# A change to a kernel

A Trainium2 kernel in raw Bass. Each change is traced through the code before it is run; then its result is given, and at the end why.

## The inputs

From the reference program:

~~~python
kernel_name = 'mk_decoder_preln_d4_seqx_r8_3357f6'
~~~

The reference program's inputs, by name, type and shape:

~~~text
x: float32 [8, 128, 128]
ctx_1024: float32 [8, 128, 128]
mask_BxSxS2_bf0: bool [8, 128, 128]
L0_attn_Wq: float32 [128, 1024]
L0_attn_Wkv: float32 [128, 64]
L0_attn_null_kv: float32 [64]
L0_attn_Wout: float32 [1024, 128]
L0_xattn_Wk: float32 [128, 128]
L0_xattn_bk: float32 [128]
L0_xattn_Wq: float32 [128, 128]
L0_xattn_bq: float32 [128]
L0_xattn_Wv: float32 [128, 128]
L0_xattn_bv: float32 [128]
L0_xattn_W1: float32 [128, 512]
L0_xattn_b1: float32 [512]
L0_xattn_W2: float32 [512, 128]
L0_xattn_b2: float32 [128]
L0_ffn_w_gate: float32 [512, 128]
L0_ffn_w_up: float32 [512, 128]
L0_ffn_w_down: float32 [128, 512]
L1_attn_in_proj_w: float32 [644, 128]
L1_attn_conv_w: float32 [384, 4]
L1_attn_conv_b: float32 [384]
L1_attn_init_states: float32 [4, 64, 64]
L1_attn_dt_bias: float32 [4]
L1_attn_A_log: float32 [4]
L1_attn_D: float32 [4]
L1_attn_norm_w: float32 [256]
L1_attn_out_proj_w: float32 [128, 256]
L1_xattn_wq_w: float32 [128, 128]
L1_xattn_wq_b: float32 [128]
L1_xattn_wk_w: float32 [128, 128]
L1_xattn_wk_b: float32 [128]
L1_xattn_wv_w: float32 [128, 128]
L1_xattn_wv_b: float32 [128]
L1_xattn_wo_w: float32 [128, 128]
L1_xattn_wo_b: float32 [128]
L1_ffn_router_scale: float32 [128]
L1_ffn_router_w: float32 [128, 8]
L1_ffn_gating_w: float32 [8, 2, 256, 128]
L1_ffn_linear_w: float32 [8, 256, 128]
L1_ffn_per_expert_scale: float32 [8]
L2_attn_Wq: float32 [128, 768]
L2_attn_Wk: float32 [128, 768]
L2_attn_Wv: float32 [128, 1536]
L2_attn_Wg: float32 [128, 1536]
L2_attn_Wo: float32 [1536, 128]
L2_attn_conv_q: float32 [768, 4]
L2_attn_conv_k: float32 [768, 4]
L2_attn_conv_v: float32 [1536, 4]
L2_attn_Wgk: float32 [128, 12]
L2_attn_Wb: float32 [128, 12]
L2_attn_b_b: float32 [12]
L2_attn_A_log: float32 [12]
L2_attn_dt_bias: float32 [12]
L2_attn_g_norm_weight: float32 [128]
L2_xattn_w_q: float32 [128, 128]
L2_xattn_b_q: float32 [128]
L2_xattn_w_k: float32 [128, 128]
L2_xattn_b_k: float32 [128]
L2_xattn_w_v: float32 [128, 128]
L2_xattn_b_v: float32 [128]
L2_xattn_w_o: float32 [128, 128]
L2_xattn_b_o: float32 [128]
L2_ffn_router_w: float32 [64, 128]
L2_ffn_correction_bias: float32 [64]
L2_ffn_up_w: float32 [64, 128, 64]
L2_ffn_down_w: float32 [64, 64, 128]
L2_ffn_shared_up_w: float32 [128, 256]
L2_ffn_shared_down_w: float32 [256, 128]
L3_attn_w_r: float32 [128, 128]
L3_attn_w_k: float32 [128, 128]
L3_attn_w_v: float32 [128, 128]
L3_attn_w_g: float32 [128, 128]
L3_attn_w_o: float32 [128, 128]
L3_attn_time_maa_k: float32 [128]
L3_attn_time_maa_v: float32 [128]
L3_attn_time_maa_r: float32 [128]
L3_attn_time_maa_g: float32 [128]
L3_attn_time_decay: float32 [16]
L3_attn_time_faaaa: float32 [16]
L3_attn_ln_g: float32 [128]
L3_attn_ln_b: float32 [128]
L3_xattn_Wq: float32 [128, 128]
L3_xattn_Wk: float32 [128, 128]
L3_xattn_Wv: float32 [128, 128]
L3_xattn_Wo: float32 [128, 128]
L3_ffn_W1: float32 [8, 128, 512]
L3_ffn_b1: float32 [8, 512]
L3_ffn_W2: float32 [8, 512, 128]
L3_ffn_b2: float32 [8, 128]
L3_ffn_Wr: float32 [128, 8]
L3_ffn_br: float32 [8]
~~~

## The kernel

This version passes the check below. Parts that the changes do not touch are left out, as marked.

~~~python
import numpy as np
import concourse.bass as bass
from concourse import mybir
F32 = mybir.dt.float32
BF16 = mybir.dt.bfloat16
U8 = mybir.dt.uint8
ALU = mybir.AluOpType
ACT = mybir.ActivationFunctionType
X = mybir.AxisListType.X
B, T, D = 8, 128, 128
H, HD = 16, 8
TOK = B * T
# ... lines 13 to 51 left out
        at, rows, cols = self.places[name]
# ... lines 53 to 55 left out
def bc(ap, axis, n):
    a = ap.unsqueeze(axis)
    shape = list(a.shape)
    shape[axis] = n
    return a.to_broadcast(shape)
# ... lines 61 to 172 left out
def multi_query_attention(nc, g, w, st):
    NH, DH, Q = 16, 64, 4
# ... lines 175 to 889 left out
    ternary, rows = TernaryWeights(nc, g, st), QuantisedRows(nc, g, st)
# ... lines 891 to 1141 left out
class GroupedRouter:
    E, G, SCALE = 64, 8, 2.5
    def __init__(self, nc, g, w, st):
# ... lines 1145 to 1147 left out
        self.score, self.biased, self.chosen, self.rest = (st.sb(s, [T, B, E]) for s in ("score", "biased", "chosen", "rest"))
# ... lines 1149 to 1169 left out
    def score_groups(self, dve, half):
        nc, G = self.nc, self.G
        score, biased, chosen, rest = (self.of(t, half) for t in (self.score, self.biased, self.chosen, self.rest))
        top1, top2, count = (self.by_group(t, half) for t in (self.top1, self.top2, self.count))
        g_biased, g_chosen, g_rest = (self.groups(t, half) for t in (self.biased, self.chosen, self.rest))
# ... lines 1175 to 1205 left out
    def choose_experts(self, dve, half):
        nc = self.nc
        biased, rest, best = (self.of(t, half) for t in (self.biased, self.rest, self.best))
# ... lines 1209 to 1211 left out
        for b in range(4):
            nc.vector.match_replace(rest[:, b, :], best[:, b, :], biased[:, b, :], NEG)
        dve.drain()
    def weigh_experts(self, dve, half):
        nc = self.nc
        score, chosen, rest, combine = (self.of(t, half) for t in (self.score, self.chosen, self.rest, self.combine))
        total = self.total[:, 4 * half:4 * half + 4]
        nc.vector.tensor_scalar(chosen, rest, NEG, None, ALU.is_equal)
# ... lines 1220 to 1502 left out
    rows, shift = g.bias_rows, st.sb("shift", [128, E * TILES])
# ... lines 1504 to 1598 left out
    rows = QuantisedRows(nc, g, st)
# ... lines 1600 to 2128 left out
def state_space(nc, g, w, st):
    norm, ahead = Norm(nc, g, st), Norm(nc, g, st, ahead=True)
    NH, DH, DS, TAPS = 4, 64, 64, 4
# ... lines 2132 to 2134 left out
    rows = (128, 128, DS, DS)
# ... lines 2136 to 2146 left out
    names = ("gain_turned", "gain_kept", "proj", "tapped", "convolved", "silu_done", "z_made", "z_kept", "dt_made", "dt_read",
             "abs_ready", "e_ready", "u_ready", "log_ready", "rate_ready", "a_ready", "skip_ready", "staged", "products",
             "decay_ready", "pairs", "summed", "gated", "squared", "rms_ready", "y_turned", "yT_kept", "made", "added")
    (gain_turned, gain_kept, proj, tapped, convolved, silu_done, z_made, z_kept, dt_made, dt_read,
     abs_ready, e_ready, u_ready, log_ready, rate_ready, a_ready, skip_ready, staged, products,
# ... lines 2152 to 2163 left out
    with nc.Block() as block:
# ... lines 2165 to 2168 left out
        def _(pool):
            def stage_decays(n):
                after(pool, products, n - 1)
# ... lines 2172 to 2197 left out
        def _(pe):
# ... lines 2199 to 2213 left out
            def mix(n):
# ... lines 2215 to 2230 left out
                last.then_inc(products, 1)
# ... lines 2232 to 2294 left out
        def _(act):
# ... lines 2296 to 2308 left out
            def exp_decays(n):
                u = n % 2
                act.wait_ge(products, n + 1)
# ... lines 2312 to 2352 left out
        def _(dve):
# ... lines 2354 to 2365 left out
            def weigh_pairs(n):
                u = n % 2
                dve.wait_ge(products, n + 1)
# ... lines 2369 to 2378 left out
                u = n % 2
                if n == 0:
                    dve.wait_ge(z_kept, 4)
                dve.wait_ge(summed, n + 1)
                nc.vector.tensor_tensor(heads(base[:, u, :]), heads(ysum[u][:, 0:DI]), bc(decay0[:, n, :], 2, DH), ALU.mult)
                dve.drain()
                nc.vector.tensor_tensor(base[:, u, :], base[:, u, :], ysum[u][:, DI:2 * DI], ALU.add)
                dve.drain()
                after(dve, y_turned, n - 1)
                after(dve, squared, n - 1)
                nc.vector.tensor_tensor(y[:, u, :], base[:, u, :], z[:, n, :], ALU.mult).then_inc(gated, 1)
            def add(n):
                dve.wait_ge(made, n + 1)
                dve.wait_ge(rms_ready, n + 1)
                nc.vector.scalar_tensor_tensor(g.x[:, n, :], out[:, 0:D], rstd[:, n:n + 1], g.x[:, n, :], ALU.mult,
                                               ALU.add).then_inc(added, 1)
            norm.take_moments(dve, 0)
            norm.take_moments(dve, 1)
            norm.scale(dve, 0)
            norm.scale(dve, 1)
            dve.wait_ge(w.loaded, 16)
            dve.wait_ge(gain_kept, 1)
            for j in range(2):
                nc.vector.tensor_scalar(w["w_out"][:, j * D:(j + 1) * D], w["w_out"][:, j * D:(j + 1) * D], gain[:, j:j + 1],
                                        None, ALU.mult)
            dve.wait_ge(dt_made, 1)
            nc.vector.tensor_tensor(dt[:], rows_of(bank[7][:, 0:B * NH], B), bc(w["dt_bias"], 1, B), ALU.add).then_inc(dt_read, 1)
            dve.drain()
            nc.vector.scalar_tensor_tensor(e[:], dt[:], -1.0, dt[:], ALU.mult, ALU.max).then_inc(abs_ready, 1)
            dve.drain()
            nc.vector.tensor_scalar(dt[:], dt[:], 0.0, None, ALU.max)
            dve.wait_ge(e_ready, 1)
            nc.vector.tensor_scalar(u1[:], e[:], 1.0, None, ALU.add).then_inc(u_ready, 1)
            convolve(0)
            dve.wait_ge(log_ready, 1)
            softplus_tail(nc, dve, e[:], u1[:], log_u[:], fix[:])
            dve.drain()
            nc.vector.tensor_tensor(dt[:], dt[:], e[:], ALU.add)
            dve.drain()
            dve.wait_ge(rate_ready, 1)
            nc.vector.scalar_tensor_tensor(a[:], dt[:], -1.0, bc(rate[:], 1, B), ALU.mult, ALU.mult).then_inc(a_ready, 1)
            for m in range(1, 6):
                convolve(m)
            dve.wait_ge(g.tables.loaded, 16)
            for s in range(B + 3):
                if s < B:
                    weigh_pairs(s)
                if s == 0:
                    convolve(6)
                if 3 <= s:
                    add(s - 3)
                if 1 <= s <= B:
                    gate(s - 1)
                if s == 1:
                    convolve(7)
                if s == B - 1:
                    dve.drain()
                    ahead.take_moments(dve, 0)
                if s == B:
                    norm.await_turned(dve, 1)
                    ahead.scale(dve, 0)
    g.norm_scaled, g.norm_kept = 1, 1
def delta_rule(nc, g, w, st):
    norm, ahead = Norm(nc, g, st), Norm(nc, g, st, ahead=True)
    NH, DK, DV, TAPS, G, NB = 12, 64, 128, 4, 4, 32
    GROUPS = NH // G
    ORDER = (2, 3, 0, 1, 4, 5, 6, 7)
    FIRST = (2, 3, 4, 0, 1, 5, 6, 7)
    bank, banks = g.bank, g.banks
    TILES = [M for M in range(8 * GROUPS) if M < 8 or M % 8 < 4]
    pool_tiles = [M for M in TILES if (M == 2 or M >= 8)]
    dve_tiles = [M for M in TILES if M not in pool_tiles]
    rate, beta, e, u1, log_u, fix = (st.sb(x, [T, B, NH]) for x in ("rate", "beta", "e", "u1", "log_u", "fix"))
    a_rate = st.sb("a_rate", [T, NH])
    c = g.region_a[:, 0:8 * TOK].rearrange("p (m b t) -> p m b t", m=8, b=B)
    spare, at = g.region_b[:, w.tile.shape[1]:], 0
    def from_spare(cols):
        nonlocal at
        at += cols
        return spare[:, at - cols:at]
# ... lines 2459 to 2465 stand in the diff
    rk, coef, unscale, qeps = (st.sb(x, [T, B, G]) for x in ("rk", "coef", "unscale", "qeps"))
    norms, norms_T = st.sb("norms", [T, 4, B, 2]), st.sb("norms_T", [128, 2 * T])
    pick = st.sb("pick", [128, 4, NB])
    AT, PT, R = (st.sb(x, [T, B, G, T]) for x in ("AT", "PT", "R"))
    solve = g.banks[:, 6:8, :].rearrange("p a (t s) -> p (a t) s", s=NB)
    blocks = st.sb("blocks", [128, NB, NB])
    later, dec, mcoef = (st.sb(x, [T, 2, G, T]) for x in ("later", "dec", "mcoef"))
    own_taps = st.sb("own_taps", [128, 3, B, T])
    ssum, rstd = st.sb("ssum", [T, 2, G]), st.sb("rstd", [T, 2, G])
    joined = blocks[:].rearrange("p t s -> p (t s)").rearrange("p (b h s) -> p b h s", b=B, h=G)
    z, yT = later[:, 0, :, :], later[:, 1, :, :]
    osq, y = dec[:, 0, :, :], dec[:, 1, :, :]
    carried = mcoef[:, 0, :, :].rearrange("p h (u s) -> p u h s", u=2)
    names = ("wo_scaled", "made", "beta_in", "beta_kept", "abs_ready", "e_ready", "u_ready", "log_ready", "rates_ready",
# ... lines 2480 to 2486 stand in the diff
    (wo_scaled, made, beta_in, beta_kept, abs_ready, e_ready, u_ready, log_ready, rates_ready,
# ... lines 2488 to 2494 stand in the diff
    def place_of(M):
        return FIRST[M] if M < 8 else ORDER[M % 8]
    def weights_of(M):
        hg, m = M // 8, place_of(M)
        name, j = ("q", 2 * hg + m) if m < 2 else ("k", 2 * hg + m - 2) if m < 4 else ("v", G * hg + m - 4)
        return w["w" + name][:, j * 128:(j + 1) * 128], w["conv_" + name][:, j * TAPS:(j + 1) * TAPS]
    def tile_of(M):
        return c[:, place_of(M), :, :]
    def pair_at(M):
        m = M % 8
        return 2 * (m % 3) if M < 8 else 2 * (m % 2)
    def nth(M):
        return TILES.index(M) + 1
    def value_half(hg, H):
        return c[:, 4 + H // 2, 4 * (H % 2):4 * (H % 2) + 4, :]
    def value_weights(hg, H):
        j = G * hg + H // 2
        return w["wv"][:, j * 128:(j + 1) * 128], w["conv_v"][:, j * TAPS:(j + 1) * TAPS]
    def projected(M):
        return banks[:, pair_at(M):pair_at(M) + 2, :].rearrange("p a (b t) -> p (a b) t", t=T)
    def tap_scratch(M, i):
        if pool_tiles.index(M) % 2 == 0:
            return own_taps[:, i, :, :]
        return (later, dec, mcoef)[i][:].rearrange("p u h t -> p (u h) t")
    def first_squares(m):
        return PT[:, 2 * m:2 * m + 2, :, :].rearrange("p b h t -> p (b h t)")
    def flat(bk):
        return rows_of(bk, G)
    def after(engine, sem, value):
        if value > 0:
            engine.wait_ge(sem, value)
    def tile_read(engine, M):
        engine.wait_ge(tapped, nth(M))
        if M in dve_tiles:
            engine.wait_ge(convolved, dve_tiles.index(M) + 1)
    def tile_done(engine, M):
        if M in dve_tiles:
            engine.wait_ge(convolved, dve_tiles.index(M) + 1)
        else:
            engine.wait_ge(pooled, pool_tiles.index(M) + 1)
    bank_y, bank_out, bank_carry, bank_norm, bank_rates = bank[0], bank[2:5], bank[1], bank[7], bank[6]
    bank_gate, bank_half = bank[4:6], bank[5:7]
    banks_keys = (banks[:, 0:2, :], banks[:, 2:4, :])
    bank_seg, bank_values, bank_join = bank[4:6], bank[6:8], bank[4:6]
    def out_of(k):
        return bank_out[k % B % 3]
    BLOCKS = [slice(NB * b, NB * b + NB) for b in range(4)]
    with nc.Block() as block:
        @block.sync
        def _(sp):
            start_loads(sp, st.loads, [])
        @block.gpsimd
        def _(pool):
            def add_taps(M):
                pool.wait_ge(tapped, nth(M))
                for i in range(3):
                    s = TAPS - 1 - i
                    if i > 0:
                        pool.drain()
                    last = nc.gpsimd.tensor_tensor(tile_of(M)[:, :, s:T], tile_of(M)[:, :, s:T],
                                                   tap_scratch(M, i)[:, :, 0:T - s], ALU.add)
                last.then_inc(pooled, 1)
            def square_tile(M, out):
                pool.wait_ge(silu_ready, nth(M))
                if M >= 8:
                    after(pool, normed, 4 * (M // 8) + M % 8)
                    after(pool, blocks_taken, M // 8)
                tile = tile_of(M).rearrange("p b t -> p (b t)")
                nc.gpsimd.tensor_tensor(out, tile, tile, ALU.mult).then_inc(squared, 1)
            def key_norms(hg, part):
                pool.wait_ge(k_norms_in, hg + 1)
                at = slice(2 * part, 2 * part + 2)
                nc.gpsimd.tensor_tensor(rk[:, at, :], rk[:, at, :], power[:, at, :], ALU.pow).then_inc(rk_ready, 1)
            def stage_decays(k):
                n, u = k % B, k % 2
                heads = slice(G * (k // B), G * (k // B) + G)
                after(pool, seg_made, k - 1)
                if n == 0:
                    pool.wait_ge(rates_ready, 1)
                    after(pool, o_made, k)
# ... lines 2575 to 2595 left out
            nc.gpsimd.memset(half_inverse[0:NB, :, :, NB:64], 0.0).then_inc(zeros_set, 1)
# ... lines 2597 to 2627 left out
        def _(pe):
# ... lines 2629 to 2645 left out
            def project_values(hg, H):
# ... lines 2647 to 2649 left out
                elif H == 1:
                    pe.wait_ge(upper_ready, 4 * hg)
# ... lines 2652 to 2669 left out
            def tile_norms(hg, m):
                if m == 0:
                    pe.wait_ge(pick_set, 1)
                    after(pe, upper_ready, 4 * hg)
# ... lines 2674 to 2676 left out
                for j in range(4):
                    squares = sq if hg else first_squares(m)
                    last = nc.tensor.matmul(bank_norm[BLOCKS[j], 0:2 * T], pick[:, ORDER[m], :], squares[:, 256 * j:256 * j + 256],
# ... lines 2680 to 2716 left out
            def turn_values(k):
# ... lines 2718 to 2726 left out
                after(pe, r_ready, k - 1)
                for h in range(G):
                    last = nc.tensor.transpose(bank_values[u][:, h * DV:(h + 1) * DV], c[:, 4 + h, n, :], g.ident)
                last.then_inc(values_made, 1)
            def join(hg, half):
                if half == 0:
                    pe.wait_ge(lower_ready, hg + 1)
                    pe.wait_ge(gate_kept, B * hg + B)
                for i in range(16):
                    n, h = 4 * half + i // G, i % G
                    q = G * n + h
                    for b in (0, 2):
                        last = nc.tensor.matmul(bank_join[half][BLOCKS[b + 1], NB * i:NB * i + NB],
                                                AT[BLOCKS[b], n, h, BLOCKS[b + 1]], lower_c[BLOCKS[b], :, q],
                                                start=True, stop=True)
                last.then_inc(join_made, 1)
            def corners(hg, half):
                if half == 0:
                    pe.wait_ge(upper_ready, 4 * hg + 2)
                pe.wait_ge(join_kept, 2 * hg + half + 1)
                pe.wait_ge(join_kept_too, 2 * hg + half + 1)
                for i in range(16):
                    n, h = 4 * half + i // G, i % G
                    q = G * n + h
                    for b in (0, 2):
                        last = nc.tensor.matmul(bank_join[half][BLOCKS[b], NB * i:NB * i + NB], joined[BLOCKS[b + 1], n, h, :],
                                                AT[BLOCKS[b + 1], n, h, BLOCKS[b + 1]], start=True, stop=True)
                last.then_inc(corner_made, 1)
                for i in range(16):
                    n, h = 4 * half + i // G, i % G
                    last = nc.tensor.matmul(bank_join[half][BLOCKS[1], NB * i:NB * i + NB], AT[BLOCKS[1], n, h, BLOCKS[1]],
                                            joined[BLOCKS[1], n, h, :], start=True, stop=True)
                last.then_inc(low_made, 1)
            def carry_beside_far_corner(k, carries, corners):
# ... lines 2761 to 2769 left out
                if corners:
                    m = n - 1 if carries else B - 1
                    if m == 0:
                        pe.wait_ge(upper_ready, 4 * hg + 4)
# ... lines 2774 to 2843 left out
                        project(first + B + j)
                    make_gate(first + 2 * j)
                    make_gate(first + 2 * j + 1)
                join(hg, 0)
                join(hg, 1)
                corners(hg, 0)
                corners(hg, 1)
                for s in range(B + 3):
                    k = first + s
                    if s <= B:
                        carry_beside_far_corner(k if s < B else k - 1, s < B, s > 0)
                    if s >= 3:
                        turn_outputs(k - 3)
                    if more and s < B:
                        project_values(hg + 1, s)
                    if 1 <= s <= B:
                        solve_values(k - 1)
                    if more and s in (0, 1, 4, 5):
                        tile_norms(hg + 1, (0, 1, None, None, 2, 3)[s])
                    if more and s in (2, 6):
                        turn_norms(hg + 1, s // 4)
                    if s >= 3:
                        project_out(k - 3)
                    if 1 <= s <= B:
                        outputs(k - 1)
                    if more and s == B + 1:
                        keys(first + B)
                        decays(first + B)
                        turn_values(first + B)
                    if not more and s == B:
                        ahead.turn(pe, 0, bank[5])
        @block.scalar
        def _(act):
            def scale_taps(M):
                hg, m = M // 8, M % 8
                act.wait_ge(proj, nth(M))
                if hg > 0:
                    act.wait_ge(keys_made, B * hg)
                taps = weights_of(M)[1]
                if M in pool_tiles:
                    j = pool_tiles.index(M)
                    after(act, pooled, j - 1)
                    if j % 2 == 1:
                        after(act, p_ready, B * hg)
                    for i in range(3):
                        nc.scalar.activation(tap_scratch(M, i), projected(M), ACT.Copy, scale=taps[:, i:i + 1])
                nc.scalar.activation(tile_of(M), projected(M), ACT.Copy, scale=taps[:, 3:4]).then_inc(tapped, 1)
            def scale_values_tap(hg, H):
                act.wait_ge(v_proj, 8 * (hg - 1) + H + 1)
                if H == 0:
                    act.wait_ge(values_made, B * hg)
                nc.scalar.activation(value_half(hg, H), rows_of(bank_half[H % 2], 4), ACT.Copy,
                                     scale=value_weights(hg, H)[1][:, 3:4]).then_inc(v_tapped, 1)
            def silu_values(hg, H):
                act.wait_ge(v_convolved, 8 * (hg - 1) + H + 1)
                tile = value_half(hg, H)
                nc.scalar.activation(tile, tile, ACT.Silu).then_inc(v_ready, 1)
            def silu(M):
                tile_done(act, M)
                tile = tile_of(M)
                nc.scalar.activation(tile, tile, ACT.Silu).then_inc(silu_ready, 1)
            def keep_norms_T(hg, r):
                act.wait_ge(normed, 4 * hg + 2 * r + 2)
                after(act, norms_turned, 2 * hg + r)
                nc.scalar.activation(norms_T[:], bank_norm[:, 0:2 * T], ACT.Copy).then_inc(norms_T_kept, 1)
            def keep_gate(k):
                n = k % B
                act.wait_ge(gate_made, k + 1)
                after(act, gated, B * (k // B))
                nc.scalar.activation(gate[:, n, :], bank_gate[n % 2], ACT.Silu).then_inc(gate_kept, 1)
            def exp_decays(k):
                n, u = k % B, k % 2
                act.wait_ge(seg_made, k + 1)
                nc.scalar.activation(bank_seg[u], bank_seg[u], ACT.Exp).then_inc(dec_ready, 1)
            def keep_blocks(k):
                n = k % B
                act.wait_ge(a_ready, k + 1)
                if n == 0 and k > 0:
                    act.wait_ge(normed, 4 * (k // B) + 4)
                for b in (0, 1):
# ... lines 2924 to 2929 stand in the diff
                if n == 0:
                    act.wait_ge(coef_ready, k // B + 1)
                    after(act, y_made, k)
                for h in range(G):
                    last = nc.scalar.activation(R[:, n, h, :], bank_values[u][:, h * DV:(h + 1) * DV], ACT.Copy,
                                                scale=unscale[:, n, h:h + 1])
# ... lines 2936 to 2941 stand in the diff
                act.wait_ge(lower_ready, hg + 1)
                after(act, carry_made, B * hg)
                nc.scalar.activation(half_inverse[BLOCKS[b], :, :, BLOCKS[b]].rearrange("p b h s -> p (b h) s"),
                                     lower_c[BLOCKS[b], :, :].rearrange("p s q -> p q s"), ACT.Copy).then_inc(lower_kept, 1)
            def keep_corners(hg, half):
                act.wait_ge(corner_made, 2 * hg + half + 1)
                for b in (0, 2):
                    last = nc.scalar.activation(AT[BLOCKS[b], 4 * half:4 * half + 4, :, BLOCKS[b + 1]].rearrange("p b h t -> p (b h) t"),
                                                rows_of(bank_join[half][BLOCKS[b], :], 16), ACT.Copy)
                last.then_inc(corner_kept, 1)
            def keep_carry(k):
                act.wait_ge(carry_made, k + 1)
                if k % B == 0 and k // B + 1 < GROUPS:
                    act.wait_ge(pooled, pool_tiles.index(k + B + 3) + 1)
                after(act, far_made, k - 1)
                nc.scalar.activation(carried[64:128, k % 2, :, :], rows_of(bank_carry[64:128, 0:256], G), ACT.Copy).then_inc(carry_kept, 1)
            def keep_far(k):
                act.wait_ge(far_made, k + 1)
                nc.scalar.activation(AT[0:64, k % B, :, 64:128], rows_of(bank_carry[0:64, 0:256], G), ACT.Copy).then_inc(far_kept, 1)
            def keep_z(k):
                act.wait_ge(y_made, k + 1)
                after(act, o_made, k)
                nc.scalar.activation(z, flat(bank_y), ACT.Copy).then_inc(z_kept, 1)
            def square(k):
                act.wait_ge(o_made, k + 1)
                after(act, var_ready, k)
                nc.scalar.activation(osq, flat(out_of(k)), ACT.Square).then_inc(squares_ready, 1)
            def keep_yT(k):
                act.wait_ge(o_turned, k + 1)
                after(act, out_made, k)
                nc.scalar.activation(yT, flat(out_of(k)), ACT.Copy).then_inc(yT_kept, 1)
            act.wait_ge(w.loaded, 16)
            nc.scalar.activation(a_rate[:], w["a_log"], ACT.Exp)
            norm.keep(act, 0, bank[6])
            norm.keep(act, 1, bank[7])
            scale_taps(0)
            scale_taps(1)
            scale_taps(2)
            scale_taps(3)
            act.wait_ge(abs_ready, 1)
            nc.scalar.activation(e[:], e[:], ACT.Exp, scale=-1.0).then_inc(e_ready, 1)
            nc.scalar.activation(beta[:], beta[:], ACT.Exp, scale=-1.0).then_inc(beta_kept, 1)
            scale_taps(4)
            scale_taps(5)
            act.wait_ge(u_ready, 1)
            nc.scalar.activation(log_u[:], u1[:], ACT.Ln).then_inc(log_ready, 1)
            silu(0)
            silu(1)
            silu(2)
            silu(3)
            scale_taps(6)
            keep_norms_T(0, 0)
            silu(4)
            scale_taps(7)
            silu(5)
            silu(6)
            silu(7)
            exp_decays(0)
            scale_values(0)
            keep_norms_T(0, 1)
            for hg in range(GROUPS):
                first, more = B * hg, hg + 1 < GROUPS
                for k in range(first + 1, first + B):
                    exp_decays(k)
# ... lines 3006 to 3011 stand in the diff
                    keep_gate(first + 2 * j)
                    keep_gate(first + 2 * j + 1)
# ... lines 3014 to 3022 stand in the diff
                    k = first + s
                    if 1 <= s <= B:
                        keep_far(k - 1)
                    if s >= 3:
                        keep_yT(k - 3)
                    if s < B:
                        keep_carry(k)
                    if more and s == 0:
                        silu(first + B + 3)
                    if more and s < B:
                        scale_values_tap(hg + 1, s)
                    if 1 <= s <= B:
                        keep_z(k - 1)
                    if more and s in (2, 6):
                        keep_norms_T(hg + 1, s // 4)
                    if more and 2 <= s <= B + 1:
                        silu_values(hg + 1, s - 2)
                    if 1 <= s <= B:
                        square(k - 1)
                    if more and s == B + 1:
                        exp_decays(first + B)
                        scale_values(first + B)
                    if not more and s == B:
                        ahead.keep(act, 0, bank[5])
        @block.vector
        def _(dve):
            def tap(M, i):
                s = TAPS - 1 - i
                tile, taps = tile_of(M)[:, :, s:T], weights_of(M)[1]
                if i == 0:
                    dve.wait_ge(tapped, M + 1)
                else:
                    dve.drain()
                last = nc.vector.scalar_tensor_tensor(tile, projected(M)[:, :, 0:T - s], taps[:, i:i + 1], tile,
                                                      ALU.mult, ALU.add)
                if i == TAPS - 2:
                    last.then_inc(convolved, 1)
            def tap_values(hg, H, i):
                s = TAPS - 1 - i
                tile, taps = value_half(hg, H)[:, :, s:T], value_weights(hg, H)[1]
                if i == 0:
                    dve.wait_ge(v_tapped, 8 * (hg - 1) + H + 1)
                else:
                    dve.drain()
                last = nc.vector.scalar_tensor_tensor(tile, rows_of(bank_half[H % 2], 4)[:, :, 0:T - s], taps[:, i:i + 1], tile,
                                                      ALU.mult, ALU.add)
                if i == TAPS - 2:
                    last.then_inc(v_convolved, 1)
            def keep_norms(hg, r):
                dve.wait_ge(norms_turned, 2 * hg + r + 1)
                tiles = slice(2 - 2 * r, 4 - 2 * r)
                for s in range(2):
                    at = (2 + s) * T
                    last = nc.vector.tensor_copy(norms[:, tiles, s::2, :].rearrange("p i j e -> p j i e"),
                                                 bank_norm[:, at:at + T].rearrange("p (j i e) -> p j i e", j=4, e=2)[:, :, tiles, :])
                last.then_inc(norms_kept, 1)
            def key_norms(hg):
                dve.drain()
                after(dve, a_ready, B * hg)
                after(dve, r_ready, B * hg)
                for j in range(2):
                    last = nc.vector.tensor_scalar(rk[:, :, 2 * j:2 * j + 2], norms[:, 2 + j, :, :], 1e-6, None, ALU.add)
                    nc.vector.tensor_scalar(unscale[:, :, 2 * j:2 * j + 2], norms[:, 2 + j, :, :], 1e-6, -1.0, ALU.add, ALU.mult)
                last.then_inc(k_norms_in, 1)
            def coefficients(hg):
                heads = slice(hg * G, hg * G + G)
                dve.drain()
                dve.wait_ge(rk_ready, 4 * hg + 4)
                after(dve, mcoef_ready, B * hg)
                nc.vector.tensor_tensor(coef[:], rk[:], beta[:, :, heads], ALU.mult)
                nc.vector.tensor_tensor(unscale[:], unscale[:], rk[:], ALU.mult)
                dve.drain()
                nc.vector.scalar_tensor_tensor(coef[:], coef[:], -1.0, rk[:], ALU.mult, ALU.mult).then_inc(coef_ready, 1)
            def query_norms():
                dve.drain()
                for j in range(2):
                    nc.vector.tensor_scalar(qeps[:, :, 2 * j:2 * j + 2], norms[:, j, :, :], 1e-6, 1e-5 * DK, ALU.add, ALU.mult)
            def scale_decays(k):
                u = k % 2
                dve.wait_ge(dec_ready, k + 1)
                dve.wait_ge(mcoef_ready, k + 1)
                if k % B == 0:
                    after(dve, var_ready, k)
                if k % B == 1:
                    after(dve, o_turned, k - 1)
                nc.vector.tensor_tensor(dec[:, u, :, :], flat(bank_seg[u]), mcoef[:, u, :, :], ALU.mult).then_inc(scaled, 1)
            def by_parity(t):
                return t.rearrange("p (j e) t -> p e j t", e=2)
            def decayed(k, half):
                return banks_keys[k % 2].rearrange("p e (j x t) -> p e j x t", j=2, x=2)[:, :, :, half, :]
            def decayed_keys(k):
                n, u = k % B, k % 2
                dve.drain()
                dve.wait_ge(keys_made, k + 1)
                if n == 0:
                    after(dve, y_made, k)
                    after(dve, o_made, k)
                nc.vector.tensor_tensor(by_parity(AT[:, n, :, :]), decayed(k, 1), by_parity(dec[:, u, :, :]),
                                        ALU.mult).then_inc(a_ready, 1)
                if k in (0, 4):
                    dve.wait_ge(normed, 2 + k // 2)
                nc.vector.tensor_tensor(by_parity(PT[:, n, :, :]), decayed(k, 0), by_parity(dec[:, u, :, :]),
                                        ALU.mult)
                if n == 0 and k > 0:
                    dve.wait_ge(normed, 4 * (k // B) + 4)
                for b in (2, 3):
                    for_pairs = blocks_in[BLOCKS[b], :, G * n:G * n + G].rearrange("p t (j e) -> p e j t", e=2)
                    last = nc.vector.tensor_tensor(for_pairs, decayed(k, 1)[BLOCKS[b], :, :, BLOCKS[b]],
                                                   by_parity(dec[BLOCKS[b], u, :, BLOCKS[b]]), ALU.mult)
                last.then_inc(p_ready, 1)
            def invert_blocks(hg):
                dve.drain()
                dve.wait_ge(blocks_act, B * (hg + 1))
# ... lines 3136 to 3159 stand in the diff
                dve.wait_ge(low_made, 2 * hg + half + 1)
                after(dve, carry_made, B * hg)
                nc.vector.tensor_copy(half_inverse[BLOCKS[1], 4 * half:4 * half + 4, :, 0:NB].rearrange("p b h s -> p (b h) s"),
                                      rows_of(bank_join[half][BLOCKS[1], :], 16)).then_inc(low_kept, 1)
            def square_sums(k):
                n, u = k % B, k % 2
                dve.wait_ge(squares_ready, k + 1)
                after(dve, rstd_ready, k - 1)
                nc.vector.tensor_reduce(ssum[:, u, :], osq, X, ALU.add)
                dve.drain()
                nc.vector.scalar_tensor_tensor(ssum[:, u, :], ssum[:, u, :], 1.0 / DV, qeps[:, n, :], ALU.mult,
                                               ALU.add).then_inc(var_ready, 1)
            def gate_outputs(k):
                n, u = k % B, k % 2
                dve.wait_ge(rstd_ready, k + 1)
                after(dve, o_turned, k)
                for h in range(G):
                    last = nc.vector.scalar_tensor_tensor(y[:, h, :], out_of(k)[:, h * DV:(h + 1) * DV], rstd[:, u, h:h + 1],
                                                          gate[:, n, h * DV:(h + 1) * DV], ALU.mult, ALU.mult)
                last.then_inc(gated, 1)
            def add_outputs(k):
                n = k % B
                dve.wait_ge(out_made, k + 1)
                nc.vector.tensor_tensor(g.x[:, n, :], g.x[:, n, :], out_of(k)[:, 0:D], ALU.add).then_inc(added, 1)
            def read_rates():
                dve.wait_ge(made, 2)
                nc.vector.tensor_tensor(rate[:], rows_of(bank_rates[:, 0:B * NH], B), bc(w["dt_bias"], 1, B), ALU.add)
                nc.vector.tensor_tensor(beta[:], rows_of(bank_rates[:, B * NH:2 * B * NH], B), bc(w["b_b"], 1, B),
                                        ALU.add).then_inc(beta_in, 1)
                dve.drain()
                nc.vector.scalar_tensor_tensor(e[:], rate[:], -1.0, rate[:], ALU.mult, ALU.max).then_inc(abs_ready, 1)
                dve.drain()
                nc.vector.tensor_scalar(rate[:], rate[:], 0.0, None, ALU.max)
            def finish_rates():
                dve.wait_ge(log_ready, 1)
                softplus_tail(nc, dve, e[:], u1[:], log_u[:], fix[:])
                dve.drain()
                nc.vector.tensor_tensor(rate[:], rate[:], e[:], ALU.add)
                dve.drain()
                nc.vector.scalar_tensor_tensor(rate[:], rate[:], -1.0, bc(a_rate[:], 1, B), ALU.mult, ALU.mult).then_inc(rates_ready, 1)
            norm.take_moments(dve, 0)
            norm.take_moments(dve, 1)
            norm.scale(dve, 0)
            norm.scale(dve, 1)
            dve.wait_ge(w.loaded, 16)
            nc.vector.tensor_scalar(w["wo"], w["wo"], w["o_norm"], None, ALU.mult).then_inc(wo_scaled, 1)
            for i in range(3):
                tap(0, i)
            for i in range(3):
                tap(1, i)
            read_rates()
            for i in range(3):
                tap(3, i)
            dve.wait_ge(e_ready, 1)
            nc.vector.tensor_scalar(u1[:], e[:], 1.0, None, ALU.add).then_inc(u_ready, 1)
            dve.wait_ge(beta_kept, 1)
            nc.vector.tensor_scalar(beta[:], beta[:], 1.0, None, ALU.add)
            dve.drain()
            nc.vector.reciprocal(beta[:], beta[:])
            for i in range(3):
                tap(4, i)
            finish_rates()
            keep_norms(0, 0)
            key_norms(0)
            for i in range(3):
                tap(5, i)
            for i in range(3):
                tap(6, i)
            coefficients(0)
            for i in range(3):
                tap(7, i)
            for hg in range(GROUPS):
                first, more = B * hg, hg + 1 < GROUPS
                if hg == 0:
                    scale_decays(0)
                    decayed_keys(0)
                    keep_norms(0, 1)
                    query_norms()
                for k in range(first + 1, first + B):
                    scale_decays(k)
# ... lines 3240 to 3287 left out
def build(nc, dram, out, layouts, first=0, last=12):
    g = Net()
    g.dram = dram
    g.banks = nc.alloc_psum_tensor("banks", [128, 8, HALF], F32)
# ... lines 3292 to 3396 left out
def every_row(v, rows=128):
# ... lines 3398 to 3490 left out
~~~

## The check

Each version is built for the chip and then run in the instruction-level simulator with its race detector on. The run must end, and the outputs must be finite and agree with the reference within bounds. A version can fail by a data race, a semaphore race, a deadlock, NaN or inf, wrong values, a read of memory that it has not written, or a refusal by the build. The simulator fills memory that was never written with NaN and refuses most reads of bytes that still belong to an earlier tile. The race detector takes semaphore waits and drains, with what follows from them, as order. Queue order serves between TensorE's matmuls and transposes, except in the row-tile case below; on another engine it does not order a compute instruction's write after an earlier compute instruction's read, whatever the distance. It also counts as data races, when nothing orders them, two engines on one PSUM bank and 32-partition quadrant, reads included; two matmuls from different row tiles of one tiling mode into one bank and quadrant; and two Pool instructions in which different Q7 cores both read or both write the same 16 partitions, the cores being counted from each operand's start partition. A wait on an engine's compute instruction covers its earlier compute instructions. Most reads of SBUF or PSUM bytes last written under another tensor's name are refused, padding included.

## Change 1, to the kernel above

~~~diff
--- before.py
+++ after.py
@@ -2459,7 +2459,7 @@
     gate = from_spare(B * G * DV).rearrange("p (b d) -> p b d", b=B)
     sq = from_spare(TOK)
     blocks_in = sq.rearrange("p (t q) -> p t q", t=NB)
-    step_out = from_spare(256)
+    products = from_spare(2 * 256)
     lower_c = g.h[:].rearrange("p b d -> p (b d)").rearrange("p (s q) -> p s q", s=NB)
     half_inverse = g.region_c[:, 0:2048].rearrange("p (b h s) -> p b h s", b=B, h=G)
     power = st.sb("power", [T, B, G])
@@ -2480,7 +2480,7 @@
              "power_set", "pick_set", "zeros_set", "proj", "tapped", "convolved", "pooled", "v_proj", "v_tapped", "v_convolved", "v_ready", "silu_ready", "squared",
              "normed", "norms_T_kept", "norms_turned", "norms_kept", "k_norms_in", "rk_ready", "coef_ready", "gate_made",
              "gate_kept", "later_ready", "mcoef_ready", "seg_made", "dec_ready", "scaled", "keys_made", "a_ready", "p_ready",
-             "blocks_act", "blocks_taken", "values_made", "r_ready", "lower_ready", "upper_ready",
+             "blocks_act", "blocks_taken", "rest_copied", "row_done", "product_made", "rest_done", "values_made", "r_ready", "lower_ready", "upper_ready",
              "join_made", "join_kept", "join_kept_too", "lower_kept", "corner_made", "corner_kept", "low_made", "low_kept",
              "carry_made", "carry_kept", "far_made", "far_kept", "y_made", "z_kept", "o_made", "squares_ready",
              "var_ready", "rstd_ready", "gated", "o_turned", "yT_kept", "out_made", "added")
@@ -2488,7 +2488,7 @@
      power_set, pick_set, zeros_set, proj, tapped, convolved, pooled, v_proj, v_tapped, v_convolved, v_ready, silu_ready, squared,
      normed, norms_T_kept, norms_turned, norms_kept, k_norms_in, rk_ready, coef_ready, gate_made,
      gate_kept, later_ready, mcoef_ready, seg_made, dec_ready, scaled, keys_made, a_ready, p_ready,
-     blocks_act, blocks_taken, values_made, r_ready, lower_ready, upper_ready,
+     blocks_act, blocks_taken, rest_copied, row_done, product_made, rest_done, values_made, r_ready, lower_ready, upper_ready,
      join_made, join_kept, join_kept_too, lower_kept, corner_made, corner_kept, low_made, low_kept,
      carry_made, carry_kept, far_made, far_kept, y_made, z_kept, o_made, squares_ready,
      var_ready, rstd_ready, gated, o_turned, yT_kept, out_made, added) = (st.sem(x) for x in names)
@@ -2924,6 +2924,10 @@
                     last = nc.scalar.activation(blocks_in[BLOCKS[b], :, G * n:G * n + G].rearrange("p t h -> p h t"),
                                                 AT[BLOCKS[b], n, :, BLOCKS[b]], ACT.Copy)
                 last.then_inc(blocks_act, 1)
+            def copy_rest(hg):
+                act.wait_ge(blocks_taken, hg + 1)
+                act.wait_ge(r_ready, B * (hg + 1))
+                nc.scalar.activation(solve[:, NB // 2:NB, :], blocks[:, NB // 2:NB, :], ACT.Copy).then_inc(rest_copied, 1)
             def scale_values(k):
                 n, u = k % B, k % 2
                 act.wait_ge(values_made, k + 1)
@@ -2936,6 +2940,7 @@
                 last.then_inc(r_ready, 1)
             def keep_join(hg, half):
                 act.wait_ge(join_made, 2 * hg + half + 1)
+                act.wait_ge(upper_ready, 4 * hg + 2)
                 nc.scalar.activation(joined[BLOCKS[3], 4 * half:4 * half + 4, :, :].rearrange("p b h s -> p (b h s)"),
                                      bank_join[half][BLOCKS[3], :], ACT.Copy).then_inc(join_kept_too, 1)
             def keep_lower(hg, b):
@@ -3006,6 +3011,7 @@
                     keep_blocks(k - 1)
                     scale_values(k)
                 keep_blocks(first + B - 1)
+                copy_rest(hg)
                 for j in range(4):
                     if more:
                         scale_taps(first + B + j)
@@ -3014,9 +3020,9 @@
                     if more and j >= 1:
                         silu(first + B + j - 1)
                 keep_lower(hg, 0)
+                keep_lower(hg, 1)
                 keep_join(hg, 0)
                 keep_join(hg, 1)
-                keep_lower(hg, 1)
                 keep_corners(hg, 0)
                 keep_corners(hg, 1)
                 for s in range(B + 3):
@@ -3136,24 +3142,38 @@
                 dve.wait_ge(r_ready, B * (hg + 1))
                 nc.vector.transpose(blocks[:], blocks_in).then_inc(blocks_taken, 1)
                 dve.drain()
-                nc.vector.tensor_copy(solve, blocks[:])
+                nc.vector.tensor_copy(solve[:, 0:NB // 2, :], blocks[:, 0:NB // 2, :])
+                rows, rests = (NB - 2) * hg, (NB - 3) * hg
+                for j in range(1, NB - 1):
+                    rest = NB - 2 - j
+                    product = products[:, 256 * (j % 2):256 * (j % 2) + rest * j].rearrange("p (i c) -> p i c", c=j)
+                    if j >= 2:
+                        dve.wait_ge(row_done, rows + j - 1)
+                    if rest > 0:
+                        nc.vector.tensor_tensor(product, bc(blocks[:, j + 2:NB, j], 2, j), bc(blocks[:, j, 0:j], 1, rest),
+                                                ALU.mult).then_inc(product_made, 1)
+                    if j == 1:
+                        dve.drain()
+                        dve.wait_ge(rest_copied, hg + 1)
+                    else:
+                        dve.wait_ge(rest_done, rests + j - 1)
+                    nc.vector.scalar_tensor_tensor(blocks[:, j + 1, 0:j], blocks[:, j, 0:j], blocks[:, j + 1, j:j + 1],
+                                                   solve[:, j + 1, 0:j], ALU.mult, ALU.add).then_inc(row_done, 1)
+                    if rest > 0:
+                        dve.wait_ge(product_made, rests + j)
+                        nc.vector.tensor_tensor(solve[:, j + 2:NB, 0:j], solve[:, j + 2:NB, 0:j], product,
+                                                ALU.add).then_inc(rest_done, 1)
+                    if j == 2:
+                        nc.vector.memset(blocks[:].rearrange("p t s -> p (t s)")[:, 0:NB * NB:NB + 1], 1.0)
                 dve.drain()
-                nc.vector.memset(solve.rearrange("p t s -> p (t s)")[:, 0:NB * NB:NB + 1], 1.0)
-                dve.drain()
-                for j in range(1, NB - 1):
-                    rest = NB - 1 - j
-                    product = step_out[:, 0:rest * j].rearrange("p (i c) -> p i c", i=rest)
-                    nc.vector.tensor_tensor(product, bc(blocks[:, j + 1:NB, j], 2, j), bc(solve[:, j, 0:j], 1, rest), ALU.mult)
-                    dve.drain()
-                    nc.vector.tensor_tensor(solve[:, j + 1:NB, 0:j], solve[:, j + 1:NB, 0:j], product, ALU.add)
-                    dve.drain()
                 after(dve, lower_kept, 2 * hg)
-                nc.vector.transpose(lower_c, solve.rearrange("p t s -> p s t")).then_inc(lower_ready, 1)
+                nc.vector.transpose(lower_c, blocks[:].rearrange("p t s -> p s t")).then_inc(lower_ready, 1)
             def place_upper(b):
                 nc.vector.transpose(AT[BLOCKS[b], :, :, BLOCKS[b]].rearrange("p b h t -> p t (b h)"),
-                                    solve[BLOCKS[b], :, :]).then_inc(upper_ready, 1)
+                                    blocks[BLOCKS[b], :, :]).then_inc(upper_ready, 1)
             def keep_join(hg, half):
                 dve.wait_ge(join_made, 2 * hg + half + 1)
+                dve.wait_ge(upper_ready, 4 * hg + 1)
                 nc.vector.tensor_copy(joined[BLOCKS[1], 4 * half:4 * half + 4, :, :].rearrange("p b h s -> p (b h s)"),
                                       bank_join[half][BLOCKS[1], :]).then_inc(join_kept, 1)
             def keep_low(hg, half):
~~~

### Trace

1. Hunks in order.
 - `step_out` (256 columns) becomes `products` (512).
 - Four semaphores are added: `rest_copied`, `row_done`, `product_made`, `rest_done`, in both the name list and the unpacking, at the same position.
 - ACT gains `copy_rest`, which writes `solve[:, 16:32]` (bank 7).
 - ACT `keep_join` gains a wait on `upper_ready`.
 - ACT calls `copy_rest(hg)` after the last `keep_blocks`, and `keep_lower(hg, 1)` moves ahead of both joins.
 - DVE `invert_blocks` is rewritten. Final rows go into `blocks`, partial sums stay in `solve` (banks 6 and 7), and products alternate between two slots.
 - `place_upper` reads `blocks`, and DVE `keep_join` gains a wait.

2. Does the new recurrence give the same matrix? Old: for each j, `solve[i, 0:j] += blocks[i, j] * solve[j, 0:j]` for all i > j.
 - New: row j+1 is finished by the fused instruction, and rows j+2 to 31 by product and add.
 - At j=1, rest=29. The product is `blocks[3:32, 1] * blocks[1, 0:1]`; row 2 column 0 becomes `blocks[1,0]*blocks[2,1] + solve[2,0]`; the add covers rows 3 to 31.
 - At j=15, rest=15. Row 16 columns 0:15 take the last term, and `solve[16]` already holds the terms of j=1 to 14.
 - At j=30, rest=0 and only row 31 is finished.
 - Column j-1 of row j needs no update from lower j, and its original value remains. Multipliers `blocks[j+2:NB, j]` lie below the diagonal in rows not yet overwritten there, since at step j, the diagonal apart, only rows up to j+1 have been written. The algebra agrees.

3. Is the diagonal set in time and never consumed early? The memset stride is 33 over 1024 elements, so 32 diagonal entries. The loop reads `blocks[j, 0:j]`, column j of rows j+1 and beyond, never the diagonal. The two copies into `solve` do read it, but the j=1 `dve.drain()` and the `rest_copied` wait precede the memset at j=2. The drain after the loop orders it before the `lower_c` transpose. The memset touches no element that a neighbouring unwaited instruction touches; this relies on accesses being compared by the bytes they address.

4. Product slots: the largest `rest * j` is 15*15=225, under 256. Slot j%2 was last read by add j-2. Iteration j-1 executed `dve.wait_ge(rest_done, rests + j - 1)` with its own j, thus add j-2 finished before product j. Across head groups, the closing drain covers this. Each region read was written by its product first, so no unwritten bytes are read.

5. Same-engine order for j at least 2, where queue order alone does not serve.
 - Product j reads `blocks[j, 0:j]`, written by fused instruction j-1; `row_done >= rows + j - 1` closes this.
 - Fused instruction j reads `solve[j+1]` after add j-1, via `rest_done`. It overwrites `blocks[j+1, 0:j]`, last read by product j-1 at column j-1, and that read preceded row j-1's increment.
 - Product j itself reads rows j+2 onward and row j, which are disjoint from row j+1.
 - Add j waits for `product_made >= rests + j`; it writes rows j+2 onward, while fused instruction j reads row j+1 of `solve`.
 Every pair is either disjoint or ordered.

6. Semaphore totals: `row_done` gets 30 increments per group, matching `(NB - 2) * hg`. `product_made` and `rest_done` get 29 each, for j=1 to 29, matching `(NB - 3) * hg`. At j=30, the wait is `rests + 29`, which add 29 meets. At hg=1, j=2 waits for 31 and 30. All three are incremented by DVE alone, `rest_copied` by ACT alone. The counts hold.

7. Does `copy_rest` collide with DVE in PSUM? `solve` rows 0:16 are 512 fp32, exactly bank 6; rows 16:32 are bank 7. DVE copies bank 6 while ACT writes bank 7, and the Trainium skill's PSUM page confines collisions to one bank and quadrant. DVE's j=1 product touches only SBUF. Its first access to `solve` afterwards follows `rest_copied`. Prior users of bank 7, `bank_values` and `bank_norm` among them, precede `blocks_taken` or the `r_ready` wait. Later PE uses of banks 6 and 7 that are printed wait on `upper_ready, 4 * hg`, which follows the whole solve.

8. Can `copy_rest` block a producer that DVE needs? `blocks_taken` needs `blocks_act` and `r_ready` at 8(hg+1), both issued by ACT before `copy_rest`. DVE has no taps for tiles M >= 8, because these belong to `pool_tiles`. No cycle appears there.

9. New aliasing: `joined` is a view of `blocks`, which `place_upper` now reads. `corners` reads `AT` diagonal blocks 1 and 3 after `upper_ready >= 4*hg + 2`, so the first two placements are those. ACT overwrites `BLOCKS[3]` after +2, whichever order they have. DVE overwrites `BLOCKS[1]` after +1, right if block 1 is placed first. The call order on DVE is left out. Blocks 0 and 2 are not written through `joined`, so their later placements still find the solved rows. The next group's transpose into `blocks` follows the drain at the head of `invert_blocks`. Reads by `lower_c` precede `join_made` through `lower_ready`.

10. Could the new waits hang? For ACT, `join_kept_too` now needs +2, but `corners(hg, 0)` already needed +2 before anything after it, including `keep_low`, could proceed; a placement behind `keep_low` would have hung the old kernel too. DVE's +1 needs one placement ahead of its own `keep_join`, in the omitted lines. `keep_lower(hg, 1)` waits only on `lower_ready` and the old carries, so its move is harmless.

11. Operands: the fused instruction has one PSUM tensor, an SBUF tensor and an SBUF `[P,1]` scalar; the add has one PSUM input. VectorE's limit of one PSUM input is kept. All start at partition 0. The transposes now read fp32 SBUF of the same shape. The 1 KiB growth of `products` in `region_b` cannot be totalled from the printed lines.

12. The riskiest access is `keep_join` overwriting `blocks` under `place_upper`, closed by the two `upper_ready` waits provided the omitted order puts block 1 first. The undrained memset is next, closed by disjoint bytes. No fault is established, so a pass is forecast.

Verdict before the run: it passes the check (chance of passing: 80 in 100).

### Result

The version passed the check. It also gave the right result on a Trainium2 chip.

## Why change 1 passed

A near version failed with a data race:

~~~text
RaceCondition: Single-core race (core 0)
WRITE(L2_attn_blocks) without proper synchronization with prior op READ(L2_attn_blocks) which is DVE instruction #957, but this WRITE is only synchronized with DVE instructions through #956.
Prior Instruction I-9259 : DVE StreamTranspose out=[dt.float32@L2_attn_AT_set+131104:[[4096, 32], [1, 32], [128, 32]]] in=[dt.float32@L2_attn_blocks_set+32768:[[1024, 32], [1, 1024]]]  update:S[L2_attn_upper_ready]++1
Current Instruction I-9262 : DVE TensorCopy wait:S[L2_attn_join_made]>=1 out=[dt.float32@L2_attn_blocks_set+32768:[[1024, 32], [1, 512]]] in=[dt.float32@banks_set+133120:[[4096, 32], [1, 512]]]  update:S[L2_attn_join_kept]++1
~~~

From that version to this one:

~~~diff
--- before.py
+++ after.py
@@ -3174,4 +3174,5 @@
             def keep_join(hg, half):
                 dve.wait_ge(join_made, 2 * hg + half + 1)
+                dve.wait_ge(upper_ready, 4 * hg + 1)
                 nc.vector.tensor_copy(joined[BLOCKS[1], 4 * half:4 * half + 4, :, :].rearrange("p b h s -> p (b h s)"),
                                       bank_join[half][BLOCKS[1], :]).then_inc(join_kept, 1)
~~~

The place most easily broken is the reuse of `blocks`. `joined` is a view of it. Before the change `place_upper` read `solve` in PSUM, so the DVE copy into `joined[BLOCKS[1], ...]` could not touch what a placement was reading. Now `place_upper` reads `blocks[BLOCKS[b], :, :]`.

The near version lacks only `dve.wait_ge(upper_ready, 4 * hg + 1)`. Its message names the pair: StreamTranspose I-9259 reads `blocks` at offset 32768, which at 1024 per partition is partition 32, block 1. TensorCopy I-9262 writes 512 columns there after only `join_made>=1`. That wait reaches back through `join` to `lower_ready`, which `invert_blocks` raises before this placement; the message says order stops at #956 and the read is #957.

The rule, from the check's text, is that queue order on DVE does not order a write after an earlier read. I-9259 itself raises `upper_ready`, so the added wait orders it. ACT's copy into `BLOCKS[3]` has its own wait, `4 * hg + 2`.

The new loop holds likewise: `row_done`, `product_made` and `rest_done` order the dependent pairs from j=2 on, and the drains, with `rest_copied` at j=1, order the rest. This version was right on the chip; whether the near version goes wrong there is not run.

The trace in hindsight. Step 9 decided it, with step 12 naming the same access and wait; the near version's message confirms that pair. Step 7 is too broad in "Later PE uses of banks 6 and 7 that are printed wait on `upper_ready, 4 * hg`": `turn_values` uses `bank_values`, banks 6 and 7, and its printed wait is `r_ready`; other waits may be left out, and the later call stands behind `tile_norms`, which does wait. The recounts of 225, 30, 29, 31 and 30 hold. Steps 9, 10 and 12 rested on the left-out order of placements. The message shows block 1's placement raising `upper_ready` just past #956, and the pass shows that +1 suffices and nothing hangs. The pass also settles the space doubt of step 11.

To carry over. When a later stage starts reading a buffer that another name also views, list the writes through that view and check that each is ordered after the new reader by a wait that covers it or an explicit drain, even on the same VectorE queue.
